# A change to a kernel

A Trainium2 kernel in raw Bass. Each change is traced through the code before it is run; then its result is given, and at the end why.

## The inputs

From the reference program:

~~~python
kernel_name = 'mk_conv_preact_d2_conv_nchw128_4916a9'
~~~

The reference program's inputs, by name, type and shape:

~~~text
x: float32 [8, 128, 256, 256]
L0_conv_w_c1: float32 [128, 512]
L0_conv_b_c1: float32 [128]
L0_conv_bn1_g: float32 [128]
L0_conv_bn1_b: float32 [128]
L0_conv_dw_w: float32 [128, 1, 3, 3]
L0_conv_dw_b: float32 [128]
L0_conv_gn_g: float32 [128]
L0_conv_gn_b: float32 [128]
L0_conv_pw1_w: float32 [128, 128]
L0_conv_pw1_b: float32 [128]
L0_conv_pw2_w: float32 [128, 128]
L0_conv_pw2_b: float32 [128]
L0_conv_w_c2: float32 [512, 128]
L0_conv_b_c2: float32 [512]
L0_conv_bn2_g: float32 [512]
L0_conv_bn2_b: float32 [512]
L1_conv_kernel: float32 [4, 4]
~~~

## The kernel

This version passes the check below. Parts that the changes do not touch are left out, as marked.

~~~python
import numpy as np
import concourse.bass as bass
from concourse import mybir
from contextlib import ExitStack
F32 = mybir.dt.float32
F32R = mybir.dt.float32r
BF16 = mybir.dt.bfloat16
ALU = mybir.AluOpType
ACT = mybir.ActivationFunctionType
AX = mybir.AxisListType
B, C, H, W = 8, 128, 256, 256
HW = H * W
H2, W2 = H // 2, W // 2
HW2 = H2 * W2
GRP = 4
NG = C // GRP
EPS = 1e-5
BANK = 512
TAPS = 9
BN_W = 6
V_BC1, V_BN1G, V_BN1B, V_DWB, V_GNG, V_GNB, V_PW1B, V_PW2B = range(8)
V_BC2, V_BN2G, V_BN2B, V_DWW = 8, 12, 16, 20
V_ALL = V_DWW + TAPS
K_ID = 0
K_G4 = K_ID + C
# ... lines 26 to 30 left out
K_QM = K_M48 + 48
K_ALL = K_QM + C // 16
# ... lines 33 to 35 left out
def shape_constants():
    k = np.zeros((128, K_ALL), np.float32)
    k[:, K_ID:K_ID + C] = np.eye(C)
# ... lines 39 to 41 left out
    for kh in range(4):
        k[:, K_TM + kh * 128:K_TM + (kh + 1) * 128] = p[:, None] - p[None, :] == kh - 2
    r = np.arange(96)
    m = np.arange(48)
    for kh in range(4):
        k[0:96, K_SM + kh * 48:K_SM + (kh + 1) * 48] = ((r[:, None] // 6 == m[None, :] // 3)
                                                        & (r[:, None] % 6 - m[None, :] % 3 == kh))
# ... lines 49 to 52 left out
class Chain:
    def __init__(self, engine, semaphore, base=0):
        self.engine, self.semaphore, self.base, self.n = engine, semaphore, base, 0
    def link(self, instruction):
        self.n += 1
        instruction.then_inc(self.semaphore, 1)
        self.engine.wait_ge(self.semaphore, self.base + self.n)
def build(nc, x, vec, wc1, pw1, pw2, wc2, kern, halo_k, const, out):
    z_d = nc.dram_tensor("z_scratch", (C, B, HW2), F32, kind="Internal").ap()
    u_d = nc.dram_tensor("u_scratch", (C, B, HW2), F32, kind="Internal").ap()
    y_d = nc.dram_tensor("y_scratch", (B, C, H, W), F32, kind="Internal").ap()
    with ExitStack() as keep:
        def sbk(name, shape, dt=F32):
            return keep.enter_context(nc.sbuf_tensor(name, shape, dt))
        V = sbk("vectors", [128, V_ALL])
        KR = sbk("blur_taps", [128, 16])
        neg_half = sbk("neg_half", [128, NG])
        x_gmean = sbk("x_group_mean", [128, B])
        x_cmean = sbk("x_channel_mean", [128, B])
        z_sum = sbk("z_sum", [128, B * CH1])
        z_sq = sbk("z_sq", [128, B * CH1])
        sem = lambda name: keep.enter_context(nc.semaphore(name))
        keepers = dict(sem=sem, V=V, KR=KR, neg_half=neg_half,
                       x_gmean=x_gmean, x_cmean=x_cmean, z_sum=z_sum, z_sq=z_sq)
        phase_conv1(nc, keepers, x, vec, wc1, kern, halo_k, const, z_d)
        K = sbk("constants", [128, K_ALL])
# ... lines 79 to 93 stand in the diff
RES = 20
STR = 4
AGAIN = CH1 - RES
ZP = 6
ZT = 2
LINKS1 = 5
CONV_ORDER = "aaaaraaaaaaaaarrraarraaararrarrr"
LOAD_ORDER = "sssssaaarsasraaaasrraaararssasasarrraaaraarr"
def numbered(order):
    seen = {}
    out = []
    for kind in order:
        out.append((kind, seen.get(kind, 0)))
        seen[kind] = seen.get(kind, 0) + 1
    return out
def chunk_of(kind, i):
    return AGAIN + i if kind == "a" else i
CONVS = numbered(CONV_ORDER)
CONV_AT = {item: q for q, item in enumerate(CONVS)}
COUNTS = [item for item in numbered(LOAD_ORDER) if item[0] != "r"]
COUNT_AT = {item: q for q, item in enumerate(COUNTS)}
STREAM = [item for item in numbered(LOAD_ORDER) if item[0] != "a"]
STREAM_AT = {item: q for q, item in enumerate(STREAM)}
FILLS0 = AGAIN // STR
FILLS = 2 * AGAIN // STR
def phase_conv1(nc, kp, x, vec, wc1, kern, halo_k, const, z_d):
    V = kp["V"]
    CW = ROWS1 * W
    ZW = CW // 4
    with ExitStack() as ctx:
        sb = lambda name, shape, dt=F32: ctx.enter_context(nc.sbuf_tensor(name, shape, dt))
        ps = lambda name, shape: ctx.enter_context(nc.psum_tensor(name, shape, F32))
        sem = kp["sem"]
        home = sb("x_resident", [128, RES, CW])
        flow = sb("x_stream", [128, STR, CW])
        stats = sb("x_stats", [128, CH1 * CW // BANK, BN_W])
# ... lines 130 to 135 left out
        mv = sb("x_mean_var", [128, 2])
# ... lines 137 to 141 left out
        bias = sb("z_bias", [128, 1])
        zp = [ps(f"z_psum{i}", [128, ZW]) for i in range(ZP)]
        small = ps("small1", [128, 4])
# ... lines 145 to 155 left out
        s_rs = sem("rstd_ready")
# ... lines 157 to 163 left out
        zv = z_d.rearrange("c b n -> b c n")
        block = ctx.enter_context(nc.Block())
        def wait_loaded(engine, b, kind, i, last):
            if kind == "a":
                engine.wait_ge(s_home[i], b * 16 + 16)
                return
            if last:
                at = i
                engine.wait_ge(s_flow[at % STR], (FILLS0 + (B - 1) * FILLS + at // STR + 1) * 16)
            else:
                at = STREAM_AT[(kind, i)]
                batch = b if kind == "r" else b - 1
                engine.wait_ge(s_flow[at % STR], batch * (FILLS * 16) + (FILLS0 + at // STR + 1) * 16)
        @block.sync
        def _(sp):
            for dst, src in ((g4[:], const[:, K_G4:K_G4 + C]), (V[:], vec), (w_sub, wc1), (kp["KR"][:], kern)):
                sp.dma_start(dst, src).then_inc(s_const, 16)
            def fetch(b, kind, i, slot):
                dst, done = (home[:, i, :], s_home[i]) if kind == "a" else (flow[:, slot, :], s_flow[slot])
                c0 = chunk_of(kind, i) * CW
                sp.dma_start(dst, xv[bass.ds(b, 1), :, c0:c0 + CW].rearrange("b c n -> c (b n)")).then_inc(done, 16)
            def wait_taken(b, less, kind, i):
                if kind == "s":
                    sp.wait_ge(s_stat, b * CH1 - less * CH1 + COUNT_AT[(kind, i)] + 1)
                else:
                    sp.wait_ge(s_conv, b * CH1 - less * CH1 + CONV_AT[(kind, i)] + 1)
# ... lines 190 to 194 left out
            def body(b, first):
                nxt = b + 1
                now = nxt - 1
                for kind, i in numbered(LOAD_ORDER):
                    into, less = (now, 0) if kind == "r" else (nxt, 1)
                    if kind == "a":
                        wait_taken(into, less, "a", i)
                        fetch(into, kind, i, 0)
                        continue
                    at = STREAM_AT[(kind, i)]
                    if at >= STR:
                        before = STREAM[at - STR]
                        wait_taken(into, less - (before[0] == "s"), *before)
                    elif first:
                        wait_taken(into, less, *flowing[at - STR])
                    else:
                        before = STREAM[at - STR]
                        wait_taken(into, less + (before[0] != "s"), *before)
                    fetch(into, kind, i, at % STR)
# ... lines 214 to 224 left out
        def _(pool):
            pool.memset(kp["neg_half"][:], -0.5).then_inc(s_set, 1)
            pool.wait_ge(s_set, 1)
            with pool.Fori(0, B) as b:
                pool.wait_ge(s_ve, b + 1)
                nc.gpsimd.tensor_tensor(rs[:], ve[:], kp["neg_half"][:, 0:1], ALU.pow).then_inc(s_rs, 1)
        @block.vector
        def _(dve):
            dve.wait_ge(s_const, 16 * 4)
            pair = w_sub.rearrange("p (a b) o -> p a b o", b=2)
            nc.vector.tensor_tensor(t_ab[:, 0:2, :], pair[:, :, 0, :], pair[:, :, 1, :], ALU.add).then_inc(s_prep, 1)
            nc.vector.tensor_tensor(t_ab[:, 2:4, :], pair[:, :, 0, :], pair[:, :, 1, :], ALU.subtract).then_inc(s_prep, 1)
# ... lines 237 to 239 left out
            nc.vector.tensor_tensor(wp[:, :, 0, :], tp[:, :, 0, :], tp[:, :, 1, :], ALU.add).then_inc(s_prep, 1)
            nc.vector.tensor_tensor(wp[:, :, 1, :], tp[:, :, 0, :], tp[:, :, 1, :], ALU.subtract).then_inc(s_prep, 1)
            dve.wait_ge(s_prep, 4)
            nc.vector.tensor_scalar(w_ph[:], w_ph[:], 0.5, None, ALU.mult).then_inc(s_prep, 1)
            dve.wait_ge(s_prep, 5)
            def count(b, q, prologue):
# ... lines 246 to 250 left out
                at = i if kind == "a" else STREAM_AT[(kind, i)] % STR
                at = i % STR if kind == "s" and prologue else at
                for k in range(CW // BANK):
                    piece = (home if kind == "a" else flow)[:, at, k * BANK:(k + 1) * BANK]
                    ins = nc.vector.bn_stats(stats[:, q * (CW // BANK) + k, :], piece)
                ins.then_inc(s_stat, 1)
            def fold(b):
                dve.wait_ge(s_stat, b * CH1 + CH1)
                nc.vector.memset(waiter[:], 0.0)
                nc.vector.bn_aggr(mv[:], stats[:].rearrange("p a b -> p (a b)")).then_inc(s_mv, 1)
# ... lines 261 to 266 left out
                ch.link(nc.vector.scalar_tensor_tensor(d[:], d[:], d[:], mv[:, 1:2], ALU.mult, ALU.add))
                ch.link(nc.vector.tensor_copy(negb[:], small[:, 0:1]))
                nc.vector.tensor_copy(mv[:, 1:2], d[:]).then_inc(s_mv, 1)
                dve.wait_ge(s_avg, b * 2 + 2)
                nc.vector.tensor_scalar(ve[:], small[:, 1:2], EPS, None, ALU.add).then_inc(s_ve, 1)
                dve.wait_ge(s_rs, b + 1)
                nc.vector.tensor_scalar(w_f[:], w_ph[:], rs[:], None, ALU.mult).then_inc(s_fold, 1)
                dve.wait_ge(s_bmm, b + 1)
                dve.wait_ge(s_sq, b * CH1 + ZP)
                nc.vector.tensor_scalar(bias[:], small[:, 2:3], -1.0, None, ALU.mult).then_inc(s_bias, 1)
                assert ch.n == LINKS1
            for q in range(CH1):
                count(0, q, True)
            with dve.Fori(0, B - 1) as b:
# ... lines 281 to 285 left out
        def _(pe):
            pe.wait_ge(s_const, 16 * 4)
            def body(b, last):
                pe.wait_ge(s_mv, b * 2 + 1)
                nc.tensor.matmul(small[:, 0:1], g4[:], mv[:, 0:1], start=True, stop=True).then_inc(s_avg, 1)
                pe.wait_ge(s_mv, b * 2 + 2)
                nc.tensor.matmul(small[:, 1:2], g4[:], mv[:, 1:2], start=True, stop=True).then_inc(s_avg, 1)
                pe.wait_ge(s_fold, b + 1)
                for p in range(4):
                    ins = nc.tensor.matmul(small[:, 2:3], w_f[:, p, :], negb[:], start=(p == 0), stop=(p == 3))
                ins.then_inc(s_bmm, 1)
                for q, (kind, i) in enumerate(CONVS):
                    wait_loaded(pe, b, kind, i, last)
                    pe.wait_ge(s_sq, b * CH1 + max(q, ZP - 1) + 1)
                    at = i if kind == "a" else (i if last else STREAM_AT[(kind, i)]) % STR
                    chunk = (home if kind == "a" else flow)[:, at, :]
                    px = chunk.rearrange("c (i a j e) -> c a e i j", a=2, e=2, j=W2)
                    for half in range(ZW // BANK):
                        rows = slice(half * 4, half * 4 + 4)
                        for p in range(4):
                            ins = nc.tensor.matmul(zp[q % ZP][:, half * BANK:(half + 1) * BANK],
                                                   w_f[:, p, :], px[:, p // 2, p % 2, rows, :],
                                                   start=(p == 0), stop=(p == 3))
                    ins.then_inc(s_conv, 1)
            with pe.Fori(0, B - 1) as b:
                body(b, False)
            body(B - 1, True)
        @block.scalar
        def _(act):
            act.sem_inc(s_sq, ZP)
            for i in range(ZT):
                act.sem_inc(s_zst[i], 16)
            with act.Fori(0, B) as b:
                act.wait_ge(s_bias, b + 1)
                for q, (kind, i) in enumerate(CONVS):
                    act.wait_ge(s_conv, b * CH1 + q + 1)
                    act.wait_ge(s_zst[q % ZT], b * 16 * (CH1 // ZT) + 16 * (q // ZT + 1))
                    nc.scalar.activation(zt[:, q % ZT, :], zp[q % ZP][:], ACT.Identity, bias=bias[:],
                                         accum_out=kp["z_sum"][:, bass.ds(b * CH1 + q, 1)]).then_inc(s_evac, 1)
                    act.wait_ge(s_evac, b * CH1 + q + 1)
                    nc.scalar.activation(zp[q % ZP][:], zp[q % ZP][:], ACT.Square, bias=bias[:],
                                         accum_out=kp["z_sq"][:, bass.ds(b * CH1 + q, 1)]).then_inc(s_sq, 1)
                    chunk = chunk_of(kind, i)
                    act.dma_start(zv[bass.ds(b, 1), :, chunk * ZW:(chunk + 1) * ZW].rearrange("b c n -> c (b n)"),
                                  zt[:, q % ZT, :]).then_inc(s_zst[q % ZT], 16)
            for i in range(ZT):
# ... lines 332 to 341 stand in the diff
LAG_GRAM = 3
LAG_DW = 3
LAG_TAPS = 4
LAG_LAST = 3
LAG_STATS = 5
AHEAD = 2
def phase_mix(nc, kp, pw1, pw2, const, z_d, u_d):
    K, V, n128, neg_half = kp["K"], kp["V"], kp["n128"], kp["neg_half"]
    gram = kp["gram"]
    with ExitStack() as ctx:
# ... lines 352 to 363 stand in the diff
        u_t = sb("u_tile", [128, 4, BANK])
        u_tr = sb("u_transposed", [128, 2, 4, C + 1])
# ... lines 366 to 384 stand in the diff
        s_pow = sem("pow_wanted2")
        s_rs = sem("rstd_ready2")
        s_bn1 = sem("bn1_ready")
        s_z = [sem(f"z_loaded{i}") for i in range(4)]
        s_h = sem("h_rows_ready")
        s_dw = sem("dw_psum_ready")
        s_pr = sem("tap_products_ready")
# ... lines 392 to 398 stand in the diff
        s_b1 = sem("pw1_bias_ready")
        s_p1 = sem("pw1_ready")
        s_g1 = sem("gelu1_ready")
        s_p2 = sem("pw2_ready")
        s_u = sem("u_ready")
        s_tr = sem("u_transposed_psum")
        s_ut = sem("u_transposed_sbuf")
        s_gm = sem("gram_step_done")
        s_gacc = sem("gram_added")
        s_ust = [sem(f"u_stored{i}") for i in range(4)]
# ... lines 409 to 467 stand in the diff
            lk = Chain(dve, s_lk)
            lk.link(nc.vector.memset(gram[:], 0.0))
            lk.link(nc.vector.reduce_sum(t[:, 0:1], kp["z_sum"][:], AX.X))
            lk.link(nc.vector.reduce_sum(t[:, 1:2], kp["z_sq"][:], AX.X))
            lk.link(nc.vector.tensor_scalar(t[:, 0:2], t[:, 0:2], 1.0 / N, None, ALU.mult))
            lk.link(nc.vector.tensor_tensor(t[:, 4:5], t[:, 0:1], t[:, 0:1], ALU.mult))
            lk.link(nc.vector.tensor_tensor(t[:, 4:5], t[:, 1:2], t[:, 4:5], ALU.subtract))
            nc.vector.tensor_scalar(t[:, 2:3], t[:, 4:5], EPS, None, ALU.add).then_inc(s_pow, 1)
            lk.link(nc.vector.tensor_tensor(t[:, 5:6], t[:, 0:1], V[:, V_BC1:V_BC1 + 1], ALU.add))
            lk.link(nc.vector.tensor_tensor(t[:, 6:7], V[:, V_BC1:V_BC1 + 1], t[:, 5:6], ALU.subtract))
            dve.wait_ge(s_rs, 1)
# ... lines 479 to 667 stand in the diff
XW = ROWS3 * W
XS = 4
US = 4
YS = 8
KS = 4
AHEAD3 = 2
LAG_SPLIT = 3
LAG_BLUR = 4
LAG_LOAD = AHEAD3 + 1
LAG_STORE = AHEAD3 + LAG_BLUR + 1
LAG_SEAM = LAG_STORE + 2
PADW = W + 4
QUAD = 4
NQ = NG // QUAD
LINKS_GN = 7
FIRST, SECOND, MIDDLE, DRAIN, END = range(5)
# ... lines 684 to 687 left out
def phase_tail(nc, kp, wc2, x, u_d, y_d, out):
    K, V, neg_half, gram, quarter = kp["K"], kp["V"], kp["neg_half"], kp["gram"], kp["quarter"]
    bn2_a, bn2_d, ll_sum, y_sq = kp["bn2_a"], kp["bn2_d"], kp["ll_sum"], kp["y_sq"]
    x_gmean, x_cmean, KR = kp["x_gmean"], kp["x_cmean"], kp["KR"]
    nm_b, rs_b = kp["nm_b"], kp["rs_b"]
    with ExitStack() as ctx:
        sb = lambda name, shape, dt=F32: ctx.enter_context(nc.sbuf_tensor(name, shape, dt))
        ps = lambda name, shape: ctx.enter_context(nc.psum_tensor(name, shape, F32))
        sem = kp["sem"]
# ... lines 697 to 704 left out
        u_t = sb("u_in", [128, US, UW])
# ... lines 706 to 734 left out
        small = cv[2]
        s_w = sem("conv2_weights_loaded")
# ... lines 737 to 740 left out
        s_rs = sem("rstd_ready3")
# ... lines 742 to 744 left out
        s_u = [sem(f"u_in_loaded{i}") for i in range(US)]
# ... lines 746 to 775 left out
        uv = u_d.rearrange("c b n -> b c n")
# ... lines 777 to 788 left out
        def _(sp):
# ... lines 790 to 832 left out
            def body(b, phase):
                for k in range(LAG_SEAM if phase == END else UNITS):
                    if phase <= MIDDLE:
                        load_unit(b, k)
                    if group_at(b, phase, k, LAG_LOAD) is not None:
                        load_group(b, k)
                    if group_at(b, phase, k, LAG_STORE) is not None:
                        store_group(b, k)
                    if group_at(b, phase, k, LAG_SEAM) is not None and (k - LAG_SEAM) % QUAD == QUAD - 1:
                        store_seam(b, k)
# ... lines 843 to 848 left out
        def _(pool):
# ... lines 850 to 857 left out
            def rests(b, phase, k):
                g = k - LAG_SPLIT
                h = g % 2
                at = b * NG - NG + g
# ... lines 862 to 876 left out
            def body(b, phase):
                for k in range(LAG_SPLIT if phase == END else UNITS):
                    if group_at(b, phase, k, LAG_SPLIT) is not None:
                        rests(b, phase, k)
                    if k == 1 and SECOND <= phase <= DRAIN:
                        pool.wait_ge(s_gve, b)
                        nc.gpsimd.tensor_tensor(st[:, 8:9], st[:, 7:8], neg_half[:, 0:1], ALU.pow).then_inc(s_grs, 1)
            phases(pool, body)
        @block.vector
        def _(dve):
# ... lines 887 to 906 left out
            for kw in range(4):
                for kh in range(4):
                    for to, first, cols in ((band, K_TM, 128), (sband, K_SM, 48)):
                        rows = 96 if to is sband else 128
# ... lines 911 to 942 left out
            def residual(b, k):
                i = k % XS
                dve.wait_ge(s_x[i], b * (16 * UNITS // XS) + 16 * (k // XS) + 16)
                dve.wait_ge(s_s2, b * UNITS + k + 1)
                nc.vector.scalar_tensor_tensor(x_t[:, i, :], d_t[:], 0.5, x_t[:, i, :],
                                               ALU.mult, ALU.add).then_inc(s_y, 1)
# ... lines 949 to 1103 left out
                def body(b, phase):
                    for k in range(LAG_BLUR if phase == END else UNITS):
                        if phase <= MIDDLE:
                            convolve(b, phase, k)
                        blurring = group_at(b, phase, k, LAG_BLUR) is not None
                        if blurring:
                            blur(b, k, 0, products)
                        if SECOND <= phase <= DRAIN and k == 1:
                            gn2_average(b, phase)
                        if SECOND <= phase <= DRAIN and k == 2:
                            gn2_tables(b, phase)
                        if blurring and (k - LAG_BLUR) % QUAD == QUAD - 1:
                            seam(b, phase, k, seam_products)
                        if blurring:
                            blur(b, k, 1, products)
# ... lines 1119 to 1181 left out
            def body(b, phase):
                for k in range(LAG_SPLIT if phase == END else UNITS):
                    if phase <= MIDDLE:
                        gelus(b, k)
                    if k >= 1 and phase <= MIDDLE:
                        finish(b, k - 1)
                    elif k == 0 and SECOND <= phase <= DRAIN:
                        finish(b - 1, UNITS - 1)
                    if group_at(b, phase, k, LAG_SPLIT) is not None:
                        split(b, phase, k)
                        if (k - LAG_SPLIT) % QUAD == 2:
                            split_seam(b, phase, k)
# ... lines 1194 to 1204 left out
        taps = a(L1_conv_kernel)[::-1, ::-1]
        rows = np.zeros((128, 4), np.float32)
# ... lines 1207 to 1235 left out
~~~

## The check

Each version is built for the chip and then run in the instruction-level simulator with its race detector on. The run must end, and the outputs must be finite and agree with the reference within bounds. A version can fail by a data race, a semaphore race, a deadlock, NaN or inf, wrong values, a read of memory that it has not written, or a refusal by the build. The simulator fills memory that was never written with NaN and refuses most reads of bytes that still belong to an earlier tile.

## Change 1, to the kernel above

~~~diff
--- before.py
+++ after.py
@@ -79,15 +79,15 @@
         n128 = sbk("mean_over_channels", [128, 128])
         quarter = sbk("quarter", [128, 128])
         gram = sbk("gram", [128, C + 1])
+        keepers.update(K=K, n128=n128, quarter=quarter, gram=gram)
+        phase_mix(nc, keepers, pw1, pw2, const, z_d, u_d)
         bn2_a = sbk("bn2_scale", [128, 4])
         bn2_d = sbk("bn2_shift", [128, 4])
         ll_sum = sbk("ll_sum", [128, B, 32])
         y_sq = sbk("y_sq", [128, B, 32])
         nm_b = sbk("neg_mean_all", [128, B * NG])
         rs_b = sbk("rstd_all", [128, B * NG])
-        keepers.update(K=K, n128=n128, quarter=quarter, gram=gram, bn2_a=bn2_a, bn2_d=bn2_d,
-                       ll_sum=ll_sum, y_sq=y_sq, nm_b=nm_b, rs_b=rs_b)
-        phase_mix(nc, keepers, pw1, pw2, const, z_d, u_d)
+        keepers.update(bn2_a=bn2_a, bn2_d=bn2_d, ll_sum=ll_sum, y_sq=y_sq, nm_b=nm_b, rs_b=rs_b)
         phase_tail(nc, keepers, wc2, x, u_d, y_d, out)
 ROWS1 = 8
 CH1 = H // ROWS1
@@ -332,10 +332,14 @@
                 act.wait_ge(s_zst[i], 16 + 16 * B * CH1 // ZT)
 R2 = BANK // W2
 STEPS = H2 // R2
+ALL2 = B * STEPS
 PE_TAPS = 2
 ACT_TAPS = 3
 DVE_TAPS = TAPS - PE_TAPS - ACT_TAPS
-LINKS_LN = 5
+BEHIND = 7
+LEAVE = STEPS + BEHIND
+BLOCKS = STEPS + 1 + BEHIND + 1
+O_SLOTS = STEPS + BEHIND - 3
 LAG_Z = 1
 LAG_TR = 1
 LAG_EVAC = 2
@@ -352,12 +356,12 @@
         sb = lambda name, shape, dt=F32: ctx.enter_context(nc.sbuf_tensor(name, shape, dt))
         ps = lambda name, shape: ctx.enter_context(nc.psum_tensor(name, shape, F32))
         sem = kp["sem"]
-        plane = sb("h_plane", [128, H2 + 2, W2 + 2])
-        o_buf = sb("depthwise_out", [128, STEPS, BANK])
+        plane = sb("h_ring", [128, 4 * BLOCKS + 2, W2 + 2])
+        o_buf = sb("depthwise_out", [128, O_SLOTS, BANK])
         z_in = sb("z_in", [128, 4, BANK])
         diag = sb("tap_diagonals", [128, PE_TAPS, C])
         w1 = sb("pw1_weights", [128, C])
-        w1f = sb("pw1_folded", [128, C])
+        w1f = sb("pw1_folded", [128, 2, C])
         w2 = sb("pw2_weights", [128, C])
         v_t = sb("gelu1_out", [128, 2, BANK])
         products = sb("tap_products", [128, 2, ACT_TAPS, BANK])
@@ -366,19 +370,20 @@
         bst = sb("o_stats", [128, STEPS, BN_W])
         mv = sb("o_mean_var", [128, 2])
         waiter = sb("waiter2", [128, 1])
-        t = sb("small_columns", [128, 8])
+        t = sb("small_columns", [128, 10])
         bn1_a = sb("bn1_scale", [128, 1])
         bn1_d = sb("bn1_shift", [128, 1])
-        b1 = sb("pw1_bias", [128, 1])
+        b1 = sb("pw1_bias", [128, 2])
         dw_p = [ps(f"dw_psum{i}", [128, BANK]) for i in range(2)]
-        p1_p = [ps(f"pw1_psum{i}", [128, BANK]) for i in range(2)]
+        p1_p = ps("pw1_psum", [128, BANK])
         p2_p = ps("pw2_psum", [128, BANK])
         tr_p = [ps(f"transpose_psum{i}", [128, BANK]) for i in range(2)]
         g_p = ps("gram_psum", [128, BANK])
-        small = g_p[:, 256:260]
+        small = ps("small2", [128, 4])
         s_w = sem("pw_weights_loaded")
-        s_k = sem("constants_loaded")
-        s_zero = sem("plane_zeroed")
+        s_id = sem("identity_loaded")
+        s_zero = sem("ring_edges_zeroed")
+        s_fill = sem("gap_rows_zeroed")
         s_lk = sem("vector_link2")
         s_lk_tap = sem("tap_link")
         s_lk_ln = sem("layer_norm_link")
@@ -392,7 +397,7 @@
         s_add = sem("tap_products_added")
         s_oo = sem("depthwise_complete")
         s_o = sem("o_stats_done")
-        s_lnm = sem("ln_means_wanted")
+        s_lnm = sem("ln_columns_ready")
         s_lna = sem("ln_average_ready")
         s_ln = sem("pw1_folded_ready")
         s_lnb = sem("pw1_bias_product")
@@ -409,59 +414,87 @@
         zv = z_d.rearrange("c b n -> b c n")
         uv = u_d.rearrange("c b n -> b c n")
         block = ctx.enter_context(nc.Block())
-        def tap(k, j):
+        def block_of(e):
+            return e // STEPS * (STEPS + 1) + e % STEPS
+        def tap(k, e):
             kh, kw = k // 3, k % 3
-            return plane[:, j * R2 + kh:j * R2 + kh + R2, kw:kw + W2]
-        def rows_of(j):
-            return plane[:, 1 + j * R2:1 + (j + 1) * R2, 1:1 + W2]
+            r = block_of(e) % BLOCKS * R2 + kh
+            return plane[:, r:r + R2, kw:kw + W2]
+        def rows_of(e):
+            r = 1 + block_of(e) % BLOCKS * R2
+            return plane[:, r:r + R2, 1:1 + W2]
+        def freed_by(at):
+            if at < BLOCKS:
+                return None
+            b, j = divmod(at - BLOCKS, STEPS + 1)
+            return b * STEPS + min(j, STEPS - 1)
+        def wait_rows(engine, e):
+            if e % STEPS == STEPS - 1:
+                engine.wait_ge(s_h, e + 1)
+                engine.wait_ge(s_fill, e // STEPS + 1)
+            else:
+                engine.wait_ge(s_h, e + 2)
         @block.sync
         def _(sp):
-            sp.dma_start(w1[:], pw1).then_inc(s_w, 16)
-            sp.dma_start(w2[:], pw2).then_inc(s_w, 16)
-            sp.dma_start(K[:], const).then_inc(s_k, 16)
-            def body(b, enters, leaves):
-                def load(j):
-                    sp.wait_ge(s_h, b * (STEPS + 1) + j + 1)
-                    sp.dma_start(z_in[:, j % 4, :],
-                                 zv[bass.ds(b, 1), :, j * BANK:(j + 1) * BANK].rearrange("b c n -> c (b n)")
-                                 ).then_inc(s_z[j % 4], 16)
-                def store(j):
-                    sp.wait_ge(s_u, (b - 1) * STEPS + j + 1)
-                    sp.dma_start(uv[bass.ds(b - 1, 1), :, j * BANK:(j + 1) * BANK].rearrange("b c n -> c (b n)"),
-                                 u_t[:, j % 4, :]).then_inc(s_ust[j % 4], 16)
-                for j in range(-AHEAD, STEPS):
-                    if enters and j + AHEAD < STEPS:
-                        load(j + AHEAD)
-                    if leaves and j >= 0:
-                        store(j)
-            body(0, True, False)
-            with sp.Fori(1, B) as b:
-                body(b, True, True)
-            body(B, False, True)
+            sp.dma_start(K[:, 0:C], const[:, 0:C]).then_inc(s_id, 16)
+            def load(e):
+                if e >= 4:
+                    sp.wait_ge(s_h, e - 3)
+                b, j = divmod(e, STEPS)
+                sp.dma_start(z_in[:, e % 4, :], zv[b, :, j * BANK:(j + 1) * BANK]).then_inc(s_z[e % 4], 16)
+            def store(l):
+                sp.wait_ge(s_u, l + 1)
+                b, j = divmod(l, STEPS)
+                sp.dma_start(uv[b, :, j * BANK:(j + 1) * BANK], u_t[:, l % 4, :]).then_inc(s_ust[l % 4], 16)
+            for p in range(-AHEAD, ALL2 + LEAVE):
+                if p + AHEAD < ALL2:
+                    load(p + AHEAD)
+                if p == 0:
+                    sp.dma_start(w1[:], pw1).then_inc(s_w, 16)
+                    sp.dma_start(w2[:], pw2).then_inc(s_w, 16)
+                    sp.dma_start(K[:, C:], const[:, C:]).then_inc(s_w, 16)
+                if p >= LEAVE:
+                    store(p - LEAVE)
+            sp.wait_ge(s_w, 48)
             for i in range(4):
-                sp.wait_ge(s_ust[i], 16 + 16 * B * STEPS // 4)
+                sp.wait_ge(s_ust[i], 16 * ALL2 // 4)
         @block.gpsimd
         def _(pool):
-            pool.memset(plane[:, 0:H2 + 2:H2 + 1, :], 0.0).then_inc(s_zero, 1)
-            pool.memset(plane[:, 1:H2 + 1, 0:W2 + 2:W2 + 1], 0.0).then_inc(s_zero, 1)
+            pool.memset(plane[:, 0:1, :], 0.0).then_inc(s_zero, 1)
+            pool.memset(plane[:, 1:4 * BLOCKS + 2, 0:W2 + 2:W2 + 1], 0.0).then_inc(s_zero, 1)
             pool.memset(u_tr[:, :, :, C:C + 1], 1.0).then_inc(s_zero, 1)
             pool.memset(n128[:], 1.0 / C).then_inc(s_zero, 1)
             pool.memset(kp["quarter"][:], 1.0 / GRP).then_inc(s_zero, 1)
+            def gap(b):
+                at = b * (STEPS + 1) + STEPS
+                last = freed_by(at)
+                if last is not None:
+                    pool.wait_ge(s_u, last + 1)
+                r = 1 + at % BLOCKS * R2
+                if at % BLOCKS == 0:
+                    pool.memset(plane[:, 4 * BLOCKS + 1, :], 0.0)
+                pool.memset(plane[:, r:r + R2, :], 0.0).then_inc(s_fill, 1)
             pool.wait_ge(s_pow, 1)
             nc.gpsimd.tensor_tensor(t[:, 3:4], t[:, 2:3], neg_half[:, 0:1], ALU.pow).then_inc(s_rs, 1)
-            with pool.Fori(0, B) as b:
-                for j in range(STEPS):
-                    pr = products[:, j % 2]
-                    for n in range(1, ACT_TAPS):
-                        pool.wait_ge(s_pr, (b * STEPS + j) * ACT_TAPS + n + 1)
-                        if n > 1:
-                            pool.wait_ge(s_add, (b * STEPS + j) * (ACT_TAPS - 1) + n - 1)
-                        nc.gpsimd.tensor_tensor(pr[:, 0, :], pr[:, 0, :], pr[:, n, :], ALU.add).then_inc(s_add, 1)
-                    pool.wait_ge(s_add, (b * STEPS + j + 1) * (ACT_TAPS - 1))
-                    pool.wait_ge(s_lk_tap, (b * STEPS + j + 1) * DVE_TAPS)
-                    nc.gpsimd.tensor_tensor(o_buf[:, j, :], o_buf[:, j, :], pr[:, 0, :], ALU.add).then_inc(s_oo, 1)
-                pool.wait_ge(s_pow, b + 2)
-                nc.gpsimd.tensor_tensor(t[:, 3:4], t[:, 2:3], neg_half[:, 0:1], ALU.pow).then_inc(s_rs, 1)
+            for e in range(ALL2 + 1):
+                b, j = divmod(e, STEPS)
+                if j == STEPS - 4:
+                    gap(b)
+                if j == 1 and b >= 1 or e == ALL2:
+                    pool.wait_ge(s_pow, b + 1)
+                    nc.gpsimd.tensor_tensor(t[:, 3:4], t[:, 2:3], neg_half[:, 0:1], ALU.pow).then_inc(s_rs, 1)
+                if e == ALL2:
+                    break
+                pr = products[:, e % 2]
+                for n in range(1, ACT_TAPS):
+                    pool.wait_ge(s_pr, e * ACT_TAPS + n + 1)
+                    if n > 1:
+                        pool.wait_ge(s_add, e * (ACT_TAPS - 1) + n - 1)
+                    nc.gpsimd.tensor_tensor(pr[:, 0, :], pr[:, 0, :], pr[:, n, :], ALU.add).then_inc(s_add, 1)
+                pool.wait_ge(s_add, (e + 1) * (ACT_TAPS - 1))
+                pool.wait_ge(s_lk_tap, (e + 1) * DVE_TAPS)
+                o = o_buf[:, e % O_SLOTS, :]
+                nc.gpsimd.tensor_tensor(o, o, pr[:, 0, :], ALU.add).then_inc(s_oo, 1)
         @block.vector
         def _(dve):
             N = float(B * HW2)
@@ -479,189 +512,195 @@
             lk.link(nc.vector.tensor_tensor(bn1_a[:], t[:, 3:4], V[:, V_BN1G:V_BN1G + 1], ALU.mult))
             nc.vector.scalar_tensor_tensor(bn1_d[:], t[:, 6:7], bn1_a[:], V[:, V_BN1B:V_BN1B + 1],
                                            ALU.mult, ALU.add).then_inc(s_bn1, 1)
-            dve.wait_ge(s_k, 16)
+            dve.wait_ge(s_id, 16)
             for k in range(PE_TAPS):
                 nc.vector.tensor_scalar(diag[:, k, :], K[:, K_ID:K_ID + C], V[:, V_DWW + k:V_DWW + k + 1],
                                         None, ALU.mult).then_inc(s_bn1, 1)
-            dve.wait_ge(s_w, 32)
-            for i in range(4):
-                dve.sem_inc(s_ust[i], 16)
-            def layer_norm(b):
-                ln = Chain(dve, s_lk_ln, b * LINKS_LN)
+            taps = Chain(dve, s_lk_tap)
+            def residual(l):
+                dve.wait_ge(s_p2, l + 1)
+                if l >= 4:
+                    dve.wait_ge(s_ust[l % 4], 16 * (l // 4))
+                    dve.wait_ge(s_tr, l - 3)
+                nc.vector.scalar_tensor_tensor(
+                    u_t[:, l % 4, :].rearrange("p (r c) -> p r c", c=W2),
+                    p2_p[:].rearrange("p (r c) -> p r c", c=W2), V[:, V_PW2B:V_PW2B + 1],
+                    rows_of(l), ALU.add, ALU.add).then_inc(s_u, 1)
+            def depthwise(e):
+                dve.wait_ge(s_dw, e + 1)
+                if e >= O_SLOTS:
+                    dve.wait_ge(s_p1, e - O_SLOTS + 1)
+                acc = dw_p[e % 2][:]
+                for n, k in enumerate(range(PE_TAPS, PE_TAPS + DVE_TAPS)):
+                    to = o_buf[:, e % O_SLOTS, :] if n == DVE_TAPS - 1 else acc
+                    taps.link(nc.vector.scalar_tensor_tensor(
+                        to.rearrange("p (r c) -> p r c", c=W2), tap(k, e),
+                        V[:, V_DWW + k:V_DWW + k + 1],
+                        acc.rearrange("p (r c) -> p r c", c=W2), ALU.mult, ALU.add))
+            def statistics(e):
+                dve.wait_ge(s_oo, e + 1)
+                nc.vector.bn_stats(bst[:, e % STEPS, :], o_buf[:, e % O_SLOTS, :]).then_inc(s_o, 1)
+            ln = Chain(dve, s_lk_ln)
+            def norm_columns(b):
                 dve.wait_ge(s_o, (b + 1) * STEPS)
                 nc.vector.memset(waiter[:], 0.0)
                 ln.link(nc.vector.bn_aggr(mv[:], bst[:].rearrange("p a b -> p (a b)")))
-                nc.vector.tensor_tensor(t[:, 0:1], mv[:, 0:1], V[:, V_DWB:V_DWB + 1], ALU.add).then_inc(s_lnm, 1)
-                dve.wait_ge(s_lna, b * 2 + 1)
-                dve.wait_ge(s_lnm, b * 2 + 1)
-                ln.link(nc.vector.tensor_tensor(t[:, 4:5], t[:, 0:1], small[:, 0:1], ALU.subtract))
-                ln.link(nc.vector.tensor_tensor(t[:, 5:6], V[:, V_DWB:V_DWB + 1], small[:, 0:1], ALU.subtract))
-                nc.vector.scalar_tensor_tensor(t[:, 1:2], t[:, 4:5], t[:, 4:5], mv[:, 1:2],
+                ln.link(nc.vector.tensor_tensor(t[:, 0:1], mv[:, 0:1], V[:, V_DWB:V_DWB + 1], ALU.add))
+                nc.vector.scalar_tensor_tensor(t[:, 1:2], t[:, 0:1], t[:, 0:1], mv[:, 1:2],
                                                ALU.mult, ALU.add).then_inc(s_lnm, 1)
-                dve.wait_ge(s_lna, b * 2 + 2)
-                nc.vector.tensor_scalar(t[:, 2:3], small[:, 1:2], EPS, None, ALU.add).then_inc(s_pow, 1)
+            def norm_variance(b):
+                dve.wait_ge(s_lna, b + 1)
+                ln.link(nc.vector.tensor_copy(t[:, 4:5], small[:, 0:1]))
+                ln.link(nc.vector.scalar_tensor_tensor(t[:, 5:6], t[:, 4:5], t[:, 4:5], small[:, 1:2],
+                                                       ALU.mult, ALU.subtract))
+                nc.vector.tensor_scalar(t[:, 2:3], t[:, 5:6], -1.0, EPS, ALU.mult, ALU.add).then_inc(s_pow, 1)
+                ln.link(nc.vector.tensor_tensor(t[:, 8:9], V[:, V_DWB:V_DWB + 1], t[:, 4:5], ALU.subtract))
+            def norm_fold(b):
                 dve.wait_ge(s_rs, b + 2)
                 ln.link(nc.vector.tensor_tensor(t[:, 6:7], t[:, 3:4], V[:, V_GNG:V_GNG + 1], ALU.mult))
-                ln.link(nc.vector.tensor_scalar(w1f[:], w1[:], t[:, 6:7], None, ALU.mult))
-                nc.vector.scalar_tensor_tensor(t[:, 7:8], t[:, 5:6], t[:, 6:7], V[:, V_GNB:V_GNB + 1],
+                ln.link(nc.vector.tensor_scalar(w1f[:, b % 2, :], w1[:], t[:, 6:7], None, ALU.mult))
+                nc.vector.scalar_tensor_tensor(t[:, 7:8], t[:, 8:9], t[:, 6:7], V[:, V_GNB:V_GNB + 1],
                                                ALU.mult, ALU.add).then_inc(s_ln, 1)
+            def norm_bias(b):
                 dve.wait_ge(s_lnb, b + 1)
-                nc.vector.tensor_tensor(b1[:], small[:, 2:3], V[:, V_PW1B:V_PW1B + 1], ALU.add).then_inc(s_b1, 1)
-                assert ln.n == LINKS_LN
-            def body(b, enters, leaves):
-                taps = Chain(dve, s_lk_tap, b * STEPS * DVE_TAPS)
-                def residual(j):
-                    dve.wait_ge(s_p2, (b - 1) * STEPS + j + 1)
-                    dve.wait_ge(s_ust[j % 4], (b - 1) * 16 * (STEPS // 4) + 16 * (j // 4 + 1))
-                    if j >= 4:
-                        dve.wait_ge(s_tr, (b - 1) * STEPS + j - 3)
-                    nc.vector.scalar_tensor_tensor(
-                        u_t[:, j % 4, :].rearrange("p (r c) -> p r c", c=W2),
-                        p2_p[:].rearrange("p (r c) -> p r c", c=W2), V[:, V_PW2B:V_PW2B + 1],
-                        rows_of(j), ALU.add, ALU.add).then_inc(s_u, 1)
-                def depthwise(j):
-                    dve.wait_ge(s_dw, b * STEPS + j + 1)
-                    acc = dw_p[j % 2][:]
-                    for n, k in enumerate(range(PE_TAPS, PE_TAPS + DVE_TAPS)):
-                        to = o_buf[:, j, :] if n == DVE_TAPS - 1 else acc
-                        taps.link(nc.vector.scalar_tensor_tensor(
-                            to.rearrange("p (r c) -> p r c", c=W2), tap(k, j),
-                            V[:, V_DWW + k:V_DWW + k + 1],
-                            acc.rearrange("p (r c) -> p r c", c=W2), ALU.mult, ALU.add))
-                def statistics(j):
-                    dve.wait_ge(s_oo, b * STEPS + j + 1)
-                    nc.vector.bn_stats(bst[:, j, :], o_buf[:, j, :]).then_inc(s_o, 1)
-                for j in range(STEPS + LAG_STATS):
-                    if leaves and j < STEPS:
-                        residual(j)
-                    if enters and LAG_TAPS <= j < STEPS + LAG_TAPS:
-                        depthwise(j - LAG_TAPS)
-                    if enters and j >= LAG_STATS:
-                        statistics(j - LAG_STATS)
-                if leaves:
-                    dve.wait_ge(s_gm, b * STEPS)
-                    nc.vector.tensor_tensor(gram[:], gram[:], g_p[:, 0:C + 1], ALU.add).then_inc(s_gacc, 1)
-                    dve.wait_ge(s_gacc, b)
-                if enters:
-                    layer_norm(b)
-            body(0, True, False)
-            with dve.Fori(1, B) as b:
-                body(b, True, True)
-            body(B, False, True)
+                nc.vector.tensor_tensor(b1[:, b % 2:b % 2 + 1], small[:, 2:3], V[:, V_PW1B:V_PW1B + 1],
+                                        ALU.add).then_inc(s_b1, 1)
+            def add_gram(b):
+                dve.wait_ge(s_gm, (b + 1) * STEPS)
+                nc.vector.tensor_tensor(gram[:], gram[:], g_p[:, 0:C + 1], ALU.add).then_inc(s_gacc, 1)
+                dve.wait_ge(s_gacc, b + 1)
+            dve.wait_ge(s_w, 48)
+            for p in range(LAG_TAPS, ALL2 + LEAVE + LAG_GRAM + 1):
+                l = p - LEAVE
+                b, j = divmod(p, STEPS)
+                if l >= STEPS and (l - LAG_GRAM - 1) % STEPS == STEPS - 1:
+                    add_gram((l - LAG_GRAM - 1) // STEPS)
+                if 0 <= l < ALL2:
+                    residual(l)
+                if j == LAG_STATS and 1 <= b <= B:
+                    norm_variance(b - 1)
+                if j == LAG_STATS + 1 and 1 <= b <= B:
+                    norm_bias(b - 1)
+                if p - LAG_TAPS < ALL2:
+                    depthwise(p - LAG_TAPS)
+                if j == LAG_STATS and 1 <= b <= B:
+                    norm_fold(b - 1)
+                if 0 <= p - LAG_STATS < ALL2:
+                    statistics(p - LAG_STATS)
+                if j == LAG_STATS - 1 and 1 <= b <= B:
+                    norm_columns(b - 1)
         @block.tensor
         def _(pe):
             pe.wait_ge(s_bn1, 1 + PE_TAPS)
-            pe.wait_ge(s_w, 32)
-            pe.wait_ge(s_k, 16)
             pe.wait_ge(s_zero, 5)
-            def body(b, enters, leaves):
-                c = b - 1
-                def taps_step(j):
-                    pe.wait_ge(s_h, 4 + b * (STEPS + 1) + j + 2)
-                    if j >= 2:
-                        pe.wait_ge(s_lk_tap, (b * STEPS + j - 1) * DVE_TAPS)
-                    for k in range(PE_TAPS):
-                        ins = nc.tensor.matmul(dw_p[j % 2][:], diag[:, k, :], tap(k, j),
-                                               start=(k == 0), stop=(k == PE_TAPS - 1))
-                    ins.then_inc(s_dw, 1)
-                def pw1_step(j):
-                    if j >= 2:
-                        pe.wait_ge(s_g1, c * STEPS + j - 1)
-                    nc.tensor.matmul(p1_p[j % 2][:], w1f[:], o_buf[:, j, :], start=True, stop=True).then_inc(s_p1, 1)
-                def pw2_step(j):
-                    pe.wait_ge(s_g1, c * STEPS + j + 1)
-                    if j >= 1:
-                        pe.wait_ge(s_u, c * STEPS + j)
-                    nc.tensor.matmul(p2_p[:], w2[:], v_t[:, j % 2, :], start=True, stop=True).then_inc(s_p2, 1)
-                def transpose_step(j):
-                    pe.wait_ge(s_u, c * STEPS + j + 1)
-                    if j >= 2:
-                        pe.wait_ge(s_ut, c * STEPS + j - 1)
-                    for q in range(4):
-                        ins = nc.tensor.transpose(tr_p[j % 2][:, q * C:(q + 1) * C],
-                                                  u_t[:, j % 4, q * C:(q + 1) * C], K[:, K_ID:K_ID + C])
-                    ins.then_inc(s_tr, 1)
-                def gram_step(j):
-                    pe.wait_ge(s_ut, c * STEPS + j + 1)
-                    for q in range(4):
-                        ins = nc.tensor.matmul(g_p[:, 0:C + 1], u_tr[:, j % 2, q, 0:C], u_tr[:, j % 2, q, :],
-                                               start=(j == 0 and q == 0), stop=(j == STEPS - 1 and q == 3))
-                    ins.then_inc(s_gm, 1)
-                if leaves:
-                    pe.wait_ge(s_b1, b)
-                    pw1_step(0)
-                for j in range(STEPS + LAG_DW):
-                    if leaves and j + 1 < STEPS:
-                        pw1_step(j + 1)
-                    if leaves and j < STEPS:
-                        pw2_step(j)
-                    if enters and j >= LAG_DW:
-                        taps_step(j - LAG_DW)
-                    if leaves and LAG_TR <= j < STEPS + LAG_TR:
-                        transpose_step(j - LAG_TR)
-                    if leaves and j >= LAG_GRAM:
-                        gram_step(j - LAG_GRAM)
-                if enters:
-                    pe.wait_ge(s_lnm, b * 2 + 1)
-                    nc.tensor.matmul(small[:, 0:1], n128[:], t[:, 0:1], start=True, stop=True).then_inc(s_lna, 1)
-                    pe.wait_ge(s_lnm, b * 2 + 2)
-                    nc.tensor.matmul(small[:, 1:2], n128[:], t[:, 1:2], start=True, stop=True).then_inc(s_lna, 1)
-                    pe.wait_ge(s_ln, b + 1)
+            def taps_step(e):
+                wait_rows(pe, e)
+                if e >= 2:
+                    pe.wait_ge(s_lk_tap, (e - 1) * DVE_TAPS)
+                for k in range(PE_TAPS):
+                    ins = nc.tensor.matmul(dw_p[e % 2][:], diag[:, k, :], tap(k, e),
+                                           start=(k == 0), stop=(k == PE_TAPS - 1))
+                ins.then_inc(s_dw, 1)
+            def pw2_step(l):
+                pe.wait_ge(s_g1, l + 1)
+                if l >= 1:
+                    pe.wait_ge(s_u, l)
+                nc.tensor.matmul(p2_p[:], w2[:], v_t[:, l % 2, :], start=True, stop=True).then_inc(s_p2, 1)
+            def pw1_step(l):
+                if l >= 1:
+                    pe.wait_ge(s_g1, l)
+                if l % STEPS == 0:
+                    pe.wait_ge(s_ln, l // STEPS + 1)
+                nc.tensor.matmul(p1_p[:], w1f[:, l // STEPS % 2, :], o_buf[:, l % O_SLOTS, :],
+                                 start=True, stop=True).then_inc(s_p1, 1)
+            def transpose_step(l):
+                pe.wait_ge(s_u, l + 1)
+                if l >= 2:
+                    pe.wait_ge(s_ut, l - 1)
+                for q in range(4):
+                    ins = nc.tensor.transpose(tr_p[l % 2][:, q * C:(q + 1) * C],
+                                              u_t[:, l % 4, q * C:(q + 1) * C], K[:, K_ID:K_ID + C])
+                ins.then_inc(s_tr, 1)
+            def gram_step(l):
+                j = l % STEPS
+                pe.wait_ge(s_ut, l + 1)
+                if j == 0 and l > 0:
+                    pe.wait_ge(s_gacc, l // STEPS)
+                for q in range(4):
+                    ins = nc.tensor.matmul(g_p[:, 0:C + 1], u_tr[:, l % 2, q, 0:C], u_tr[:, l % 2, q, :],
+                                           start=(j == 0 and q == 0), stop=(j == STEPS - 1 and q == 3))
+                ins.then_inc(s_gm, 1)
+            for p in range(LAG_DW, ALL2 + LEAVE + LAG_GRAM):
+                l = p - LEAVE
+                b, j = divmod(p, STEPS)
+                if p == LAG_DW + 1:
+                    pe.wait_ge(s_w, 48)
+                if 0 <= l < ALL2:
+                    pw2_step(l)
+                if 0 <= l + 1 < ALL2:
+                    pw1_step(l + 1)
+                if j == LAG_STATS and 1 <= b <= B:
+                    pe.wait_ge(s_lnm, b)
+                    nc.tensor.matmul(small[:, 0:2], n128[:], t[:, 0:2], start=True, stop=True).then_inc(s_lna, 1)
+                if j == LAG_STATS + 1 and 1 <= b <= B:
+                    pe.wait_ge(s_ln, b)
                     nc.tensor.matmul(small[:, 2:3], w1[:], t[:, 7:8], start=True, stop=True).then_inc(s_lnb, 1)
-            body(0, True, False)
-            with pe.Fori(1, B) as b:
-                body(b, True, True)
-            body(B, False, True)
+                if p - LAG_DW < ALL2:
+                    taps_step(p - LAG_DW)
+                if 0 <= l - LAG_TR < ALL2:
+                    transpose_step(l - LAG_TR)
+                if 0 <= l - LAG_GRAM:
+                    gram_step(l - LAG_GRAM)
         @block.scalar
         def _(act):
-            act.sem_inc(s_h, 4)
             act.wait_ge(s_bn1, 1)
             act.wait_ge(s_zero, 2)
-            def body(b, enters, leaves):
-                c = b - 1
-                def gelu_first(j):
-                    act.wait_ge(s_z[j % 4], b * 16 * (STEPS // 4) + 16 * (j // 4 + 1))
-                    if leaves:
-                        act.wait_ge(s_u, c * STEPS + j + 1)
-                    nc.scalar.activation(rows_of(j), z_in[:, j % 4, :].rearrange("p (r c) -> p r c", c=W2),
-                                         ACT.Gelu, scale=bn1_a[:], bias=bn1_d[:]).then_inc(s_h, 1)
-                def gelu_second(j):
-                    act.wait_ge(s_p1, c * STEPS + j + 1)
-                    if j >= 2:
-                        act.wait_ge(s_p2, c * STEPS + j - 1)
-                    nc.scalar.activation(v_t[:, j % 2, :], p1_p[j % 2][:], ACT.Gelu, bias=b1[:]).then_inc(s_g1, 1)
-                def evacuate(j):
-                    act.wait_ge(s_tr, c * STEPS + j + 1)
-                    if j >= 2:
-                        act.wait_ge(s_gm, c * STEPS + j - 1)
-                    nc.scalar.activation(u_tr[:, j % 2, :, 0:C], tr_p[j % 2][:].rearrange("p (q c) -> p q c", c=C),
-                                         ACT.Copy).then_inc(s_ut, 1)
-                def tap_last(j):
-                    act.wait_ge(s_h, 4 + b * (STEPS + 1) + j + 2)
-                    if j >= 2:
-                        act.wait_ge(s_oo, b * STEPS + j - 1)
-                    for n in range(ACT_TAPS):
-                        k = TAPS - ACT_TAPS + n
-                        nc.scalar.activation(products[:, j % 2, n, :].rearrange("p (r c) -> p r c", c=W2), tap(k, j),
-                                             ACT.Copy, scale=V[:, V_DWW + k:V_DWW + k + 1]).then_inc(s_pr, 1)
-                if leaves:
-                    act.wait_ge(s_b1, b)
-                for j in range(STEPS + LAG_LAST):
-                    if leaves and j < STEPS:
-                        gelu_second(j)
-                    if enters and LAG_Z <= j < STEPS + LAG_Z:
-                        gelu_first(j - LAG_Z)
-                        if j == STEPS:
-                            act.wait_ge(s_h, 4 + b * (STEPS + 1) + STEPS)
-                            act.sem_inc(s_h, 1)
-                    if leaves and LAG_EVAC <= j < STEPS + LAG_EVAC:
-                        evacuate(j - LAG_EVAC)
-                    if enters and j >= LAG_LAST:
-                        tap_last(j - LAG_LAST)
-            body(0, True, False)
-            with act.Fori(1, B) as b:
-                body(b, True, True)
-            body(B, False, True)
+            def gelu_first(e):
+                act.wait_ge(s_z[e % 4], 16 * (e // 4 + 1))
+                at = block_of(e)
+                last = freed_by(at)
+                if last is not None:
+                    act.wait_ge(s_u, last + 1)
+                rows = z_in[:, e % 4, :].rearrange("p (r c) -> p r c", c=W2)
+                if at % BLOCKS == BLOCKS - 1:
+                    nc.scalar.activation(plane[:, 0, 1:1 + W2], rows[:, R2 - 1, :], ACT.Gelu,
+                                         scale=bn1_a[:], bias=bn1_d[:])
+                if at % BLOCKS == 0 and at > 0:
+                    nc.scalar.activation(plane[:, 4 * BLOCKS + 1, 1:1 + W2], rows[:, 0, :], ACT.Gelu,
+                                         scale=bn1_a[:], bias=bn1_d[:])
+                nc.scalar.activation(rows_of(e), rows, ACT.Gelu, scale=bn1_a[:], bias=bn1_d[:]).then_inc(s_h, 1)
+            def gelu_second(l):
+                b = l // STEPS
+                act.wait_ge(s_p1, l + 1)
+                if l >= 2:
+                    act.wait_ge(s_p2, l - 1)
+                if l % STEPS == 0:
+                    act.wait_ge(s_b1, b + 1)
+                nc.scalar.activation(v_t[:, l % 2, :], p1_p[:], ACT.Gelu, bias=b1[:, b % 2:b % 2 + 1]).then_inc(s_g1, 1)
+            def evacuate(l):
+                act.wait_ge(s_tr, l + 1)
+                if l >= 2:
+                    act.wait_ge(s_gm, l - 1)
+                nc.scalar.activation(u_tr[:, l % 2, :, 0:C], tr_p[l % 2][:].rearrange("p (q c) -> p q c", c=C),
+                                     ACT.Copy).then_inc(s_ut, 1)
+            def tap_products(e):
+                wait_rows(act, e)
+                if e >= 2:
+                    act.wait_ge(s_oo, e - 1)
+                for n in range(ACT_TAPS):
+                    k = TAPS - ACT_TAPS + n
+                    nc.scalar.activation(products[:, e % 2, n, :].rearrange("p (r c) -> p r c", c=W2), tap(k, e),
+                                         ACT.Copy, scale=V[:, V_DWW + k:V_DWW + k + 1]).then_inc(s_pr, 1)
+            for p in range(LAG_Z, ALL2 + LEAVE + LAG_EVAC):
+                l = p - LEAVE
+                if 0 <= l < ALL2:
+                    gelu_second(l)
+                if p - LAG_Z < ALL2:
+                    gelu_first(p - LAG_Z)
+                if 0 <= l - LAG_EVAC:
+                    evacuate(l - LAG_EVAC)
+                if 0 <= p - LAG_LAST < ALL2:
+                    tap_products(p - LAG_LAST)
 ROWS3 = 8
 UNITS = H // ROWS3
 UW = ROWS3 * W // 4
~~~

### Trace

1. Hunks in order:
 - Keepers: `bn2_a`, `bn2_d`, `ll_sum`, `y_sq`, `nm_b`, `rs_b` are allocated after `phase_mix`.
 - Constants: ALL2=256, BEHIND=7, LEAVE=39, BLOCKS=41, O_SLOTS=36 (STEPS=32, R2=4).
 - Buffers: `plane` becomes a 166-row ring, `o_buf` gets 36 slots, `w1f` and `b1` two each. `p1_p` becomes one bank, and `small` gets its own.
 - Semaphores: `s_id` and `s_fill` are new, `s_k` goes.
 - SP, Pool, DVE, PE and ACT: the Fori loops become one unrolled pipeline over e and l, with LayerNorm split into stages.

2. Space. Ring 166·130·4=86,320; `o_buf` 73,728; `z_in` and `u_t` 16,384; `u_tr` 4,128; `products` 12,288; `v_t` 4,096; `diag`, `w1`, `w1f`, `w2` 3,072; `bst` and small columns 836. Sum 200,852.
 V, KR, `neg_half`, the x means, `z_sum` and `z_sq` add 2,420; `n128`, `quarter` and `gram` 1,540. The printed parts of K (128+128+512+192+48+8 columns) give 4,064. Total 208,876, against about 212,992 usable by the Trainium skill's SBUF page. Some definitions of K's columns are left out, but about 4,000 bytes remain. With the moved keepers (4,128) it would not have fitted, and nothing in `phase_mix` names them.
 PSUM: 2+1+1+2+1+1 = 8 banks.

3. Loads. `load(e)` waits s_h>=e-3, so `gelu_first(e-4)` has freed the slot. Slot counts 16*(e//4+1) match one load in flight per slot. `store(l)` waits s_u>=l+1; `residual(l)` waits s_ust>=16*(l//4), the l//4 earlier stores of the slot. The last wait is 1024 = 16·64. `s_w` is waited only at its full 48; the identity comes through `s_id`, then `s_bn1` to PE.

4. Ring geometry. Position i holds rows 1+4i to 4+4i; row 0 mirrors the last row of position 40, row 165 the first row of position 0. Element 0 reads row 0, zeroed. Element 39 (at=40) writes row 0; element 40 (at=41) writes row 165 before its s_h increment. `wait_rows` for 39 asks s_h>=41, which covers that copy, since ACT's queue is strict FIFO.

5. Could a gap land on position 40 and leave row 0 unzeroed? Gaps 33b+32 mod 41 are 32, 24, 16, 8, 0, 33, 25, 17. Only b=4 wraps, to position 0, and there `if at % BLOCKS == 0` zeroes row 165, read by element 159 at position 40. Image 5 starts at position 1 and reads row 4, in the gap. No position 40 occurs.

6. Does element 39 overwrite row 0, without a `freed_by` wait, while element 0 still needs it? ACT reaches it at p=40, after `gelu_second(0)` at p=39, which waited s_p1>=1; `pw1_step(0)` waited s_ln>=1, after all 32 statistics of image 0. Those taps are finished.

7. General reuse. at=81 is e=79: `freed_by` gives element 39, so s_u>=40. A finished residual implies its image's norm, hence all its taps, neighbours and mirror rows included.
 Overwriting a gap is different, because the next image's first element reads it. at=205 (e=199) replaces gap 164 and waits s_u>=160. DVE ran `depthwise(160)` at p=164 and `statistics(160)`, which waits s_oo, at p=165, both before `residual(159)` at p=198. So PE, DVE, and ACT through Pool have all finished reading.

8. Gap writes. `gap(b)` runs on Pool before e=32b+28 and waits for `residual(32b-8)`, at DVE p=32b+31, ahead of `depthwise(32b+27)` there. Pool's preceding add needs that depthwise, so no cycle forms. The row-165 memset has no increment, but the next memset on Pool does; each core takes the same partitions of both in program order, and an instruction completes only when every core is done. The last element waits s_fill>=b+1; the first element of the next image follows it on PE and ACT.

9. ACT blocking. `gelu_first(e)` runs at p=e+1 and needs residual e-40 or e-39, at DVE p=e-1 or e. That needs `gelu_second` of the same l at ACT p<=e. DVE at p=e asks for `taps_step(e-4)`, s_h up to e-2. No cycle.

10. `o_buf`. `depthwise(36)` at p=40 waits s_p1>=1; `pw1_step(0)` sits at PE p=38 and needs `norm_fold(0)` at DVE p=37. In general pw1(e-36) is at p=e+2, before p=e+4.

11. LayerNorm, image 0. `statistics(31)` and `norm_columns(0)` at p=36 raise s_lnm to 1. PE p=37 writes small[:,0:2]. DVE p=37 takes `norm_variance`, s_pow=2; Pool at e=33 waits s_pow>=2 and gives s_rs=2, before its adds of 33. `norm_fold(0)` follows `depthwise(33)` and needs only that pow. At p=38 PE does pw1(0), then the bias product; `norm_bias` sets s_b1=1, and ACT p=39 waits for it.
 Middle, p=69 and 70: `residual(30)` and `residual(31)` get their pw2 before the statistics matmuls on PE; pw1(32) waits s_ln>=2, set at p=69. Last: Pool at e=256 waits s_pow>=9, set by `norm_variance(7)` at p=261.
 The value is E[t0²+var] minus the mean squared, negated and given EPS; the shift in t[:,8:9] is dwb minus mean. It is the same quantity as before. Each DVE op has at most one tensor input in PSUM.

12. Does `small` collide? PE's write of column 2 waits s_ln, after the linked reads of columns 0 and 1. The next image's write waits s_lnm, which follows `norm_bias` on DVE.

13. Single `p1_p`: pw1(l) waits s_g1>=l, so gelu(l-1) has read the bank. pw2(l) waits s_u>=l; `v_t` is guarded by s_p2>=l-1; `tr_p`, `u_tr` and `u_t` by s_ut, s_gm, s_tr and s_ust. `w1f` and `b1` slots are reused two images later, behind finished residuals.

14. Gram. `add_gram(0)` at DVE p=74 waits s_gm>=32 (PE p=73); `gram_step(32)` at PE p=74 waits s_gacc>=1. Last: gram 255 at p=297 and `add_gram(7)` at p=298, both inside their ranges. ACT evacuates 255 at p=296.

15. Weighing. No unordered access, cycle or wrong row is found. The riskiest new access is the overwriting of gap rows and mirror rows; `act.wait_ge(s_u, last + 1)`, with DVE's program order and `statistics` behind s_oo, closes it, apart from element 39's write of row 0 (step 6) and the row-165 memset in `gap(4)`, ahead of which Pool itself waits for s_u. What remains is the space margin, with part of K's layout left out. The forecast is a pass.

Verdict before the run: it passes the check (chance of passing: 86 in 100).

### Result

The version passed the check.

## Why change 1 passed

A near version deadlocked:

~~~text
DeadlockException: Deadlock detected!
simulate(): machine quiescent with 13 timeline(s) still parked — deadlock:
  The program has branches, so an instruction said to be still to come may never run.
  Core 0: DVE is stuck at I-9557 (Memset, kernel.py:546): o_stats_done (Sem160) is 256 and must be >= 288. Everything found on this core that adds to it has run; DVE I-9401 (BNStats, kernel.py:542) is the last in program order.
  Core 0: PE is stuck at I-14719 (Matmult, kernel.py:644): ln_columns_ready (Sem161) is 8 and must be >= 9. DVE I-9562 (TensorScalarPtr, kernel.py:549) would add 1, but comes 3 instructions after I-9557, where DVE is stuck.
[cut]
~~~

From that version to this one:

~~~diff
--- before.py
+++ after.py
@@ -578,15 +578,15 @@
                 if 0 <= l < ALL2:
                     residual(l)
-                if j == LAG_STATS + 0 and 1 <= b:
+                if j == LAG_STATS and 1 <= b <= B:
                     norm_variance(b - 1)
-                if j == LAG_STATS + 1 and 1 <= b:
+                if j == LAG_STATS + 1 and 1 <= b <= B:
                     norm_bias(b - 1)
                 if p - LAG_TAPS < ALL2:
                     depthwise(p - LAG_TAPS)
-                if j == LAG_STATS + 0 and 1 <= b:
+                if j == LAG_STATS and 1 <= b <= B:
                     norm_fold(b - 1)
                 if 0 <= p - LAG_STATS < ALL2:
                     statistics(p - LAG_STATS)
-                if j == LAG_STATS - 1 and 1 <= b:
+                if j == LAG_STATS - 1 and 1 <= b <= B:
                     norm_columns(b - 1)
         @block.tensor
@@ -640,8 +640,8 @@
                 if 0 <= l + 1 < ALL2:
                     pw1_step(l + 1)
-                if j == LAG_STATS and b >= 1:
+                if j == LAG_STATS and 1 <= b <= B:
                     pe.wait_ge(s_lnm, b)
                     nc.tensor.matmul(small[:, 0:2], n128[:], t[:, 0:2], start=True, stop=True).then_inc(s_lna, 1)
-                if j == LAG_STATS + 1 and b >= 1:
+                if j == LAG_STATS + 1 and 1 <= b <= B:
                     pe.wait_ge(s_ln, b)
                     nc.tensor.matmul(small[:, 2:3], w1[:], t[:, 7:8], start=True, stop=True).then_inc(s_lnb, 1)
~~~

The place most easily broken is the tail of the unrolled pipeline. DVE runs `for p in range(LAG_TAPS, ALL2 + LEAVE + LAG_GRAM + 1)`, so p reaches 298; PE reaches 297. With `b, j = divmod(p, STEPS)`, b is 9 from p=288, although there are only B=8 images. The drain therefore meets j=4, 5 and 6 once more, at p=292, 293 and 294.

`1 <= b <= B` keeps the norm calls out of that ninth pass.

The near version tested only `1 <= b`. At p=292 it called `norm_columns(8)`, whose wait `(b + 1) * STEPS` is 288. `statistics` stops at ALL2=256, so the message shows `o_stats_done` at 256 with every increment run, and DVE parked at the Memset after that wait. PE at p=293 ran `pe.wait_ge(s_lnm, b)` with b=9 while the count was 8; the missing increment comes 3 instructions behind DVE's stop. `add_gram(7)`, at p=298, was never reached. The rule comes from the code and the message: a wait above the total of all increments never ends. On a chip the near version would likely hang too (not run).

Elsewhere, `act.wait_ge(s_u, last + 1)` orders reuse of the ring, and the version's run reported no race.

The trace in hindsight. The forecast was right. Steps 3 to 14 closed the ring and slot risks, but one sign is wrong: step 11 says E[t0²+var] minus the mean squared, negated, while the code forms the mean squared minus E[t0²+var] and negates that, so its conclusion stands. The byte sum 208,876, the gap positions, 32b-8 in step 8, and p=261, 297 and 298 all recount correctly.

There is one gap. Step 11 follows the norm only to `norm_variance(7)` at p=261, and step 14 takes the drain only for gram and evacuation. Neither tests the norm conditions at p=292 to 294, where b=9, so `1 <= b <= B`, the very line the near version lacked, is not named.

Step 2 rested partly on K columns that are left out; the pass settles that the build found room. It also bears out, for the checker, the ordering argued in steps 6 to 9.

To carry over. When a loop over images is unrolled into one pipeline whose drain runs past the last image, evaluate every modulo-triggered call at the drain's last trips, and compare each wait there with the total of all increments.
